# Hypergraph convolution, self-attention and a gated spectral filter layer with residuals

A Trainium2 kernel in raw Bass, and a series of changes to it. Each change is traced through the code, then its result is given.

The kernel normalises each row of `x`, builds a radius hypergraph from Gram matrices, applies the hypergraph convolution with batch norm and a gated activation, then runs softmax self-attention and a spectral filter whose length an expert choice masks. Each engine has its own straight-line program in one block, with the Python loops unrolled over batches, halves and filter groups. The tensor engine writes the PSUM banks `chainA`, `chainB`, `gbank` and the four-bank `quad`; the scalar and vector engines copy results out to SBUF, and Pool prepares masks and filter scaling. Warm-up matmuls from `keep_busy` write into banks between uses. Named semaphores order all traffic between engines, and `link`, `mark` and `settle` order dependent work inside the vector engine.

## The inputs

The reference program's inputs, by name, type and shape:

~~~text
x: float32 [4, 32, 16, 16]
L0_conv_W_fc: float32 [32, 32]
L0_conv_b_fc: float32 [32]
L0_conv_gamma: float32 [32]
L0_conv_beta: float32 [32]
L1_ffn_sigma: float32 [16]
L1_ffn_phi: float32 [1024, 16]
L1_ffn_M_u: float32 [4, 3, 32, 32]
L1_ffn_M_phi_plus: float32 [4, 16, 32, 32]
L1_ffn_M_phi_minus: float32 [4, 16, 32, 32]
L1_ffn_log_weights: float32 [4]
L1_ffn_gumbel: float32 [4]
~~~

## The kernel

This version passes the check below.

~~~python
from contextlib import ExitStack
import numpy as np
import concourse.bass as bass
from concourse import mybir
ALU = mybir.AluOpType
ACT = mybir.ActivationFunctionType
F32 = mybir.dt.float32
F16 = mybir.dt.float16
I32 = mybir.dt.int32
AX_X = mybir.AxisListType.X
RMAX = bass.bass_isa.ReduceOp.max
B, C, T = 4, 32, 256
P = B * C
HT = T // 2
NX = 4
K = 16
NTAU = 3
PH = P // C
PA = P // C
NM = T // PH
NS = NM // PA
NG = 4
EG = C // NG
PAD = PH
BN_EPS = 1e-5
GN_EPS = 1e-5
LN_EPS = 1e-5
RADIUS2 = 16.0 ** 2
USCALE = 256.0
PTOP = 16.0
TINY = 1e-15
IDENT, CENTER, SAME_C, REP_K = (n * P for n in range(4))
SIGN = 4 * P
COL32 = SIGN + 2
BMASK = COL32 + B
NCONST = BMASK + B * 6
P_WT, P_BIAS, P_GAMMA, P_BETA, P_SIGMA, P_LOGW, P_GUMBEL = 0, P, 2 * P, 2 * P + 1, 2 * P + 2, 2 * P + 3, 2 * P + 7
P_EXPERT = P_GUMBEL + NX
P_RANK = P_EXPERT + NX
NSMALL = P_RANK + NX
WARM_START, WARM_BN, WARM_Z, WARM_LN2, WARM_VAR = 7, 8, 5, 2, 3
def stu_hybrid_kernel(nc, x, consts, small, mfilt, phi, mu, out):
    with ExitStack() as ctx:
        def sb(name, shape, dt=F32):
            return ctx.enter_context(nc.sbuf_tensor(name, shape, dt))
        sems = {}
        def sem(name):
            if name not in sems:
                sems[name] = ctx.enter_context(nc.semaphore("s_" + name))
            return sems[name]
        bank = [ctx.enter_context(nc.psum_tensor(f"bank{i}", [P, 512], F32)) for i in range(4)]
        quad = ctx.enter_context(nc.psum_tensor("quad", [P, 4, 512], F32))
        chainA, chainB, gbank = bank[0], bank[1], (bank[2][:, :], bank[3][:, :])
        x_sb = sb("x_sb", [P, T])
        cst = sb("cst", [P, NCONST])
        ident16 = sb("ident16", [P, P], F16)
        sml = sb("sml", [P, NSMALL])
        m_sb = sb("m_sb", [P, C * C])
        phi_sb = sb("phi_sb", [P, T])
        phis = sb("phis", [P, T])
        mu_sb = sb("mu_sb", [P, NX, C])
        mumix = sb("mumix", [P, NX, C])
        mtap = sb("mtap", [P, C])
        halfblk = sb("halfblk", [P, B, P], F16)
        hq = sb("hq", [P, 2, T], F16)
        busy = sb("busy", [P, 512], F16)
        spare = sb("spare", [P, 8])
        cover = sb("cover", [P, NX])
        mask0 = sb("mask0", [P, T + PH * PA])
        maskp = sb("maskp", [P, T])
        eps = sb("eps", [P, 4])
        lg = sb("lg", [P, 6 * NX])
        tiny = sb("tiny", [P, 32])
        wsum = sb("wsum", [P, 2, NX])
        rw = sb("rw", [P, P])
        amaxp = sb("amaxp", [P, 1])
        amaxm = sb("amaxm", [P, 2])
        rowmax = sb("rowmax", [P, 1])
        mumax = sb("mumax", [P, NX])
        gmaxp = sb("gmaxp", [P, 1])
        gmaxm = sb("gmaxm", [P, 2])
        mst = sb("mst", [P, C, C], F16)
        phst = sb("phst", [P, T], F16)
        gh = sb("gh", [P, NM, C], F16)
        gl = sb("gl", [P, NM, C], F16)
        g0 = sb("g0", [P, C])
        st = sb("st", [P, 8])
        h = sb("h", [P, T])
        blk = sb("blk", [P, B, T])
        hsq = sb("hsq", [P, T])
        sqj = sb("sqj", [P, B, T])
        thr = sb("thr", [P, 2, B])
        hgraph = sb("hgraph", [P, B, 2, T])
        deg = sb("deg", [P, 2, B])
        rdeg = sb("rdeg", [P, 2, B])
        rdegb = sb("rdegb", [P, 2, B, C])
        rdegc = sb("rdegc", [P, T])
        xe = sb("xe", [P, 2, P])
        edgec = sb("edgec", [P, T])
        edget = sb("edget", [P, 2, B, C])
        conv = sb("conv", [P, T])
        bnst = sb("bnst", [P, B, 6])
        y = sb("y", [P, T])
        th = sb("th", [P, T])
        x1 = sb("x1", [P, T])
        xm = sb("xm", [P, T])
        sq = sb("sq", [P, T])
        std = sb("std", [P, 8])
        rstd = sb("rstd", [P, 8])
        rstdb = sb("rstdb", [P, 2, B, C])
        z = sb("z", [P, T])
        zt = sb("zt", [P, 2, B, C])
        e_sb = sb("e_sb", [P, B, 2, T])
        den = sb("den", [P, 2, B])
        o_sb = sb("o_sb", [P, T])
        t2 = sb("t2", [P, T])
        u32 = sb("u32", [P, T])
        u2 = sb("u2", [P, 2, PAD + T], F16)
        v2 = sb("v2", [P, 2, B, T], F16)
        yb = sb("yb", [P, B, T])
        res = sb("res", [P, T])
        ident = cst[:, IDENT:IDENT + P]
        logits, expl, soft, ranked, wts, onehot = (lg[:, n * NX:(n + 1) * NX] for n in range(6))
        lmax, lsum, smax, ws, sig, sc_m, isc, p2_m, sc_phi, p2_phi, lrec, bnd, fmax = \
            (tiny[:, n:n + 1] for n in range(13))
        mean, var, gstd, grstd = (st[:, n:n + 1] for n in range(4))
        bnaff = sb("bnaff", [P, 8])
        bstd, brstd, ba, bb, ba2, bb2 = (bnaff[:, n + 2:n + 3] for n in range(6))
        rs6 = sb("rs6", [P, 6])
        cs6 = sb("cs6", [P, 6])
        block = ctx.enter_context(nc.Block())
        mixbank = (gbank[0], quad[:, 1, :])
        gacc = (gbank[0], gbank[1], quad[:, 2, :], quad[:, 3, :])
        @block.sync
        def _(sp):
            sp.dma_start(x_sb[:, :], x).then_inc(sem("x_in"), 16)
            sp.dma_start(phi_sb[:, :], phi).then_inc(sem("phi_in"), 16)
            sp.dma_start(m_sb[:, :], mfilt).then_inc(sem("m_in"), 16)
            sp.dma_start(cst[:, :], consts).then_inc(sem("const_in"), 16)
            sp.dma_start(mu_sb[:, :, :], mu.rearrange("p (i f) -> p i f", i=NX)).then_inc(sem("mu_in"), 16)
            sp.wait_ge(sem("res"), 1)
            sp.dma_start(out, res[:, :]).then_inc(sem("out"), 16)
            sp.wait_ge(sem("out"), 16)
        @block.gpsimd
        def _(pool):
            step = [0]
            def link(ins):
                step[0] += 1
                ins.then_inc(sem("pool_step"), 1)
                pool.wait_ge(sem("pool_step"), step[0])
            link(pool.memset(halfblk[:, :, :], 0.0))
            for b in range(B):
                pool.memset(halfblk[32 * b:32 * b + 32, b, :], 0.5).then_inc(sem("halfblk"), 1)
            pool.wait_ge(sem("halfblk"), B)
            pool.memset(blk[:, :, :], 0.0).then_inc(sem("zero"), 1)
            pool.memset(u2[:, :, 0:PAD], 0.0).then_inc(sem("zero"), 1)
            pool.wait_ge(sem("amaxp"), 1)
            pool.wait_ge(sem("zero"), 2)
            pool.partition_all_reduce(gmaxp[:, :], amaxp[:, :], P, RMAX).then_inc(sem("gmaxp"), 1)
            pool.wait_ge(sem("const_in"), 16)
            pool.wait_ge(sem("scale_phi"), 1)
            pool.wait_ge(sem("gmaxp"), 1)
            link(pool.tensor_scalar(phis[:, :], phi_sb[:, :], sc_phi, 0.0, ALU.mult, ALU.add))
            link(pool.tensor_tensor(phis[:, :].rearrange("p (m s) -> p m s", s=2),
                                    phis[:, :].rearrange("p (m s) -> p m s", s=2),
                                    cst[:, SIGN:SIGN + 2].unsqueeze(1).broadcast_to([P, HT, 2]), ALU.mult))
            link(pool.tensor_scalar(phst[:, :], phis[:, :], 1.0, 0.0, ALU.mult, ALU.add))
            for g in (1, 3):
                r = slice(32 * g, 32 * g + 32)
                pool.tensor_tensor(phst[r, :], phis[r, :], phst[r, :], ALU.subtract).then_inc(sem("phst"), 1)
            pool.wait_ge(sem("amaxm"), 2)
            pool.wait_ge(sem("phst"), 2)
            pool.partition_all_reduce(gmaxm[:, :], amaxm[:, :], P, RMAX).then_inc(sem("gmaxm"), 1)
            pool.wait_ge(sem("mu_in"), 16)
            pool.wait_ge(sem("wts"), 1)
            pool.wait_ge(sem("gmaxm"), 1)
            link(pool.tensor_tensor(mumix[:, :, :], mu_sb[:, :, :], wts.unsqueeze(2).broadcast_to([P, NX, C]),
                                    ALU.mult))
            link(pool.tensor_tensor(mumix[:, 0:2, :], mumix[:, 0:2, :], mumix[:, 2:4, :], ALU.add))
            link(pool.tensor_tensor(mtap[:, :], mumix[:, 0, :], mumix[:, 1, :], ALU.add))
            pool.wait_ge(sem("scale_m"), 1)
            link(pool.tensor_scalar(mtap[:, :], mtap[:, :], sc_m, 0.0, ALU.mult, ALU.add))
            link(pool.tensor_scalar(mtap[:, :], mtap[:, :], sc_phi, 0.0, ALU.mult, ALU.add))
            pool.wait_ge(sem("onehot"), 1)
            link(pool.tensor_scalar(cover[:, :], onehot, isc, 0.0, ALU.mult, ALU.add))
            for i in range(1, NX):
                link(pool.tensor_tensor(cover[:, i:i + 1], cover[:, i:i + 1], cover[:, i - 1:i], ALU.add))
            link(pool.memset(mask0[:, :], 0.0))
            for i in range(NX):
                lo = 0 if i == NX - 1 else T >> (i + 1)
                seg = mask0[:, lo:T >> i]
                pool.tensor_scalar(seg, seg, cover[:, i:i + 1], 0.0, ALU.add, ALU.add).then_inc(sem("mask"), 1)
            pool.wait_ge(sem("mask"), NX)
            for a in range(PA):
                r = slice(32 * a, 32 * a + 32)
                pool.tensor_scalar(maskp[r, :], mask0[r, PH * a:PH * a + T], 1.0, 0.0, ALU.mult, ALU.add)\
                    .then_inc(sem("mask"), 1)
            for q in range(NG):
                pool.wait_ge(sem(f"g_low{q}"), 1)
            pool.wait_ge(sem("mask"), NX + PA)
            link(pool.tensor_tensor(g0[:, :], gh[:, 0, :], gl[:, 0, :], ALU.add))
            link(pool.tensor_tensor(g0[:, :], g0[:, :], mtap[:, :], ALU.add))
            link(pool.tensor_scalar(gh[:, 0, :], g0[:, :], 1.0, 0.0, ALU.mult, ALU.add))
            pool.tensor_tensor(gl[:, 0, :], g0[:, :], gh[:, 0, :], ALU.subtract).then_inc(sem("g_ready"), 1)
        @block.scalar
        def _(act):
            act.dma_start(sml[:, :], small).then_inc(sem("small_in"), 16)
            loads = []
            def tables(func):
                loads.append(func)
                act.activation(spare[:, len(loads) - 1:len(loads)], eps[:, 0:1], func)
            def g_high(q):
                act.wait_ge(sem("g_psum"), q + 1)
                act.activation(gh[:, :, EG * q:EG * q + EG].rearrange("p m e -> p e m"),
                               gacc[q].rearrange("p (e m) -> p e m", e=EG), ACT.Copy)\
                   .then_inc(sem(f"g_high{q}"), 1)
            act.wait_ge(sem("eps"), 1)
            tables(ACT.Sqrt)
            act.wait_ge(sem("gn_mv"), 1)
            act.activation(gstd, var, ACT.Sqrt, bias=eps[:, 0:1]).then_inc(sem("gn_std"), 1)
            act.wait_ge(sem("small_in"), 16)
            act.activation(sig, sml[:, P_SIGMA:P_SIGMA + 1], ACT.Sqrt).then_inc(sem("sig"), 1)
            act.wait_ge(sem("sig"), 1)
            act.activation(sig, sig, ACT.Sqrt).then_inc(sem("sig"), 1)
            act.wait_ge(sem("h"), 1)
            act.activation(hq[:, 0, :], h[:, :], ACT.Square).then_inc(sem("hsq_high"), 1)
            act.wait_ge(sem("zero"), 1)
            for b in (2, 3):
                r = slice(32 * b, 32 * b + 32)
                act.activation(blk[r, b, :], h[r, :], ACT.Copy).then_inc(sem("blk_a"), 1)
            act.wait_ge(sem("logits"), 1)
            act.activation(expl, ranked, ACT.Exp, accum_out=lsum).then_inc(sem("expl"), 1)
            for n, bk in enumerate((chainA, chainB)):
                act.wait_ge(sem("sqj_psum"), n + 1)
                act.activation(sqj[:, 2 * n:2 * n + 2, :], bk[:, :].rearrange("p (b t) -> p b t", b=2), ACT.Copy)\
                   .then_inc(sem("sqj"), 1)
            tables(ACT.Sqrt)
            act.wait_ge(sem("const_in"), 16)
            act.activation(ident16[:, :], ident, ACT.Copy).then_inc(sem("ident16"), 1)
            act.wait_ge(sem("edge_psum"), 1)
            act.activation(edgec[:, :], chainA[:, 0:T], ACT.Copy).then_inc(sem("edgec"), 1)
            act.wait_ge(sem("rdegc_psum"), 1)
            act.activation(rdegc[:, :], chainA[:, 0:T], ACT.Copy).then_inc(sem("rdegc"), 1)
            for n in range(2):
                act.wait_ge(sem("mix_psum"), n + 1)
                act.activation(mst[:, 16 * n:16 * n + 16, :], mixbank[n].rearrange("p (e d) -> p e d", d=C),
                               ACT.Copy).then_inc(sem("mst_high"), 1)
            act.wait_ge(sem("bn_mv"), 1)
            act.activation(bstd, bnaff[:, 1:2], ACT.Sqrt, bias=eps[:, 1:2]).then_inc(sem("bn_std"), 1)
            tables(ACT.Exp)
            act.wait_ge(sem("halves"), 1)
            act.activation(th[:, :], conv[:, :], ACT.Tanh, scale=ba2, bias=bb2).then_inc(sem("th"), 1)
            g_high(0)
            tables(ACT.Sqrt)
            act.wait_ge(sem("xm_psum"), 1)
            act.activation(sq[:, :], quad[:, 0, 0:T], ACT.Square).then_inc(sem("sq"), 1)
            act.wait_ge(sem("var_psum"), 1)
            act.activation(std[:, :], chainA[:, T:T + 2 * B], ACT.Sqrt, bias=eps[:, 2:3]).then_inc(sem("std"), 1)
            tables(ACT.Exp)
            for b in (2, 3):
                act.wait_ge(sem("z"), 1)
                r = slice(32 * b, 32 * b + 32)
                act.activation(blk[r, b, :], z[r, :], ACT.Copy).then_inc(sem("blk_a"), 1)
            g_high(2)
            g_high(3)
            act.wait_ge(sem("zt_psum"), 1)
            act.activation(zt[:, :, :, :].rearrange("p h b c -> p (h b c)"), chainB[:, 0:T], ACT.Copy)\
               .then_inc(sem("zt"), 1)
            for b in range(B):
                act.wait_ge(sem("scores"), b + 1)
                for n in range(2):
                    act.activation(e_sb[:, b, n, :], quad[:, b, n * T:(n + 1) * T], ACT.Exp,
                                   accum_out=den[:, n, b:b + 1]).then_inc(sem("exp"), 1)
            act.wait_ge(sem("av"), 1)
            act.activation(o_sb[:, :], chainA[:, 0:T], ACT.Copy).then_inc(sem("o"), 1)
            g_high(1)
            tables(ACT.Sqrt)
            act.wait_ge(sem("xm_psum"), 2)
            act.activation(sq[:, :], quad[:, 0, 0:T], ACT.Square).then_inc(sem("sq"), 1)
            act.wait_ge(sem("var_psum"), 2)
            act.activation(std[:, :], chainA[:, T:T + 2 * B], ACT.Sqrt, bias=eps[:, 3:4], scale=USCALE ** -2)\
               .then_inc(sem("std"), 1)
            for bk in range(3):
                act.wait_ge(sem("v_psum"), bk + 1)
                act.activation(v2[:, bk // 2, 2 * (bk % 2):2 * (bk % 2) + 2, :],
                               quad[:, bk, :].rearrange("p (b t) -> p b t", b=2), ACT.Copy).then_inc(sem("v"), 1)
        @block.tensor
        def _(pe):
            def g_psum(n):
                pe.wait_ge(sem("phst"), 2)
                pe.wait_ge(sem("mst_low"), n // 2 + 1)
                for e in range(EG):
                    for q in range(PH):
                        mm = pe.matmul(gacc[n][32 * q:32 * q + 32, NM * e:NM * e + NM],
                                       mst[:, EG * n + e, :], phst[:, q:T:PH], start=True, stop=True)
                mm.then_inc(sem("g_psum"), 1)
            def keep_busy(dst, count):
                for _ in range(count):
                    pe.matmul(dst, busy[:, 0:P], busy[:, :], start=True, stop=True)
            def turn(dst, src, signal):
                for n in range(2):
                    mm = pe.transpose(dst[:, n * P:(n + 1) * P], src[:, n * P:(n + 1) * P], ident)
                mm.then_inc(sem(signal), 1)
            def turn_rows(dst, rows, signal):
                for n in range(2):
                    for b in range(B):
                        mm = pe.matmul(dst[32 * b:32 * b + 32, n * P:(n + 1) * P],
                                       rows[:, n * B + b:n * B + b + 1].broadcast_to([P, C]), ident,
                                       start=True, stop=True)
                mm.then_inc(sem(signal), 1)
            def gram(b, src, signal, nth):
                if nth == 1 and b >= 2:
                    pe.wait_ge(sem(f"g_low{b}"), 1)
                if b < 2:
                    pe.wait_ge(sem("blk_v"), 2 * nth + b + 1)
                else:
                    pe.wait_ge(sem("blk_a"), 2 * nth + b - 1)
                for n in range(2):
                    mm = pe.matmul(quad[:, b, n * T:(n + 1) * T], blk[:, b, n * HT:(n + 1) * HT], src[:, :],
                                   start=True, stop=True)
                mm.then_inc(sem(signal), 1)
            def mix(n):
                pe.matmul(mixbank[n], rw[:, :], m_sb[:, 512 * n:512 * n + 512], start=True, stop=True)\
                  .then_inc(sem("mix_psum"), 1)
            def edge_sums(b):
                pe.wait_ge(sem("compare"), 2 * b + 2)
                for n in range(2):
                    mm = pe.matmul(chainA[32 * b:32 * b + 32, 0:T], xe[:, n, 32 * b:32 * b + 32], hgraph[:, b, n, :],
                                   start=(n == 0), stop=(n == 1))
                return mm
            pe.wait_ge(sem("busy"), 1)
            keep_busy(gbank[1], WARM_START)
            pe.wait_ge(sem("h"), 1)
            gram(0, h, "gram", 0)
            pe.wait_ge(sem("hsq_high"), 1)
            pe.wait_ge(sem("hsq_low"), 1)
            pe.wait_ge(sem("halfblk"), B)
            for b in range(B):
                for part in range(2):
                    mm = pe.matmul((chainA, chainB)[b // 2][:, (b % 2) * T:(b % 2) * T + T], halfblk[:, b, :],
                                   hq[:, part, :], start=(part == 0), stop=(part == 1))
                if b % 2:
                    mm.then_inc(sem("sqj_psum"), 1)
                if b == 1:
                    for n in range(2):
                        for part in range(2):
                            mm = pe.matmul(gbank[0][:, n * B:(n + 1) * B], hq[:, part, n * HT:(n + 1) * HT],
                                           halfblk[:, :, 0], start=(part == 0), stop=(part == 1))
                    mm.then_inc(sem("sqi_psum"), 1)
            gram(1, h, "gram", 0)
            pe.wait_ge(sem("small_in"), 16)
            for n in range(2):
                mm = pe.matmul(gbank[1][:, n * P:(n + 1) * P], h[:, n * HT:(n + 1) * HT], sml[:, P_WT:P_WT + P],
                               start=True, stop=True)
            mm.then_inc(sem("xe_psum"), 1)
            gram(2, h, "gram", 0)
            gram(3, h, "gram", 0)
            pe.wait_ge(sem("xe"), 1)
            pe.wait_ge(sem("sqj"), 1)
            for b in range(B):
                mm = edge_sums(b)
            mm.then_inc(sem("edge_psum"), 1)
            pe.wait_ge(sem("const_in"), 16)
            pe.wait_ge(sem("edgec"), 1)
            pe.wait_ge(sem("sqj"), 2)
            turn(chainB, edgec, "edget_psum")
            pe.wait_ge(sem("rdeg"), 1)
            turn_rows(chainA, rdeg[:, :, :].rearrange("p h b -> p (h b)"), "rdegc_psum")
            pe.wait_ge(sem("edget"), 1)
            for n in range(2):
                for b in range(B):
                    mm = pe.matmul(quad[32 * b:32 * b + 32, 0, 0:T], edget[:, n, b, :], hgraph[:, b, n, :],
                                   start=(n == 0), stop=(n == 1))
            mm.then_inc(sem("vert_psum"), 1)
            pe.wait_ge(sem("m_in"), 16)
            pe.wait_ge(sem("rw"), 1)
            pe.wait_ge(sem("thr"), 1)
            mix(0)
            mix(1)
            pe.wait_ge(sem("bnst"), 1)
            pe.matmul(chainB[:, 0:B * 6], cst[:, SAME_C:SAME_C + P], bnst[:, :, :].rearrange("p b s -> p (b s)"),
                      start=True, stop=True).then_inc(sem("bn_psum"), 1)
            g_psum(0)
            g_psum(1)
            pe.wait_ge(sem("bn_mv"), 1)
            keep_busy(chainB[:, :], WARM_BN)
            pe.wait_ge(sem("x1"), 1)
            pe.matmul(quad[:, 0, 0:T], cst[:, CENTER:CENTER + P], x1[:, :], start=True, stop=True)\
              .then_inc(sem("xm_psum"), 1)
            g_psum(2)
            def variance(n_th):
                pe.wait_ge(sem("sq"), n_th)
                for n in range(2):
                    mm = pe.matmul(chainA[:, T + n * B:T + (n + 1) * B], sq[:, n * P:(n + 1) * P], cst[:, COL32:COL32 + B],
                                   start=True, stop=True)
                mm.then_inc(sem("var_psum"), 1)
            variance(1)
            g_psum(3)
            pe.wait_ge(sem("rstd"), 1)
            turn_rows(chainA, rstd, "rstdc_psum")
            keep_busy(chainB[:, :], WARM_Z)
            pe.wait_ge(sem("z"), 1)
            gram(0, z, "scores", 1)
            turn(chainB, z, "zt_psum")
            for b in range(1, B):
                gram(b, z, "scores", 1)
            pe.wait_ge(sem("zt"), 1)
            for b in range(B):
                pe.wait_ge(sem("exp"), 2 * b + 2)
                for n in range(2):
                    mm = pe.matmul(chainA[32 * b:32 * b + 32, 0:T], zt[:, n, b, :], e_sb[:, b, n, :],
                                   start=(n == 0), stop=(n == 1))
            mm.then_inc(sem("av"), 1)
            pe.wait_ge(sem("rstd"), 2)
            turn_rows(chainB, rstd, "rden_psum")
            pe.wait_ge(sem("t2"), 1)
            pe.matmul(quad[:, 0, 0:T], cst[:, CENTER:CENTER + P], t2[:, :], start=True, stop=True)\
              .then_inc(sem("xm_psum"), 1)
            pe.matmul(chainB[:, 0:T], ident, t2[:, :], start=True, stop=False, skip_group_check=True)
            pe.wait_ge(sem("g_low1"), 1)
            keep_busy(gbank[1], WARM_LN2)
            variance(2)
            keep_busy(gbank[1], WARM_VAR)
            pe.wait_ge(sem("rstd"), 3)
            turn_rows(chainA, rstd, "rstdc_psum")
            pe.wait_ge(sem("ident16"), 1)
            pe.wait_ge(sem("zero"), 2)
            pe.wait_ge(sem("xm"), 2)
            def to_phases(part, signal):
                pe.wait_ge(sem(signal), 1)
                for b in range(B):
                    for q in range(PH):
                        mm = pe.matmul(quad[32 * q:32 * q + 32, 2 * part + b // 2, (b % 2) * T:(b % 2) * T + T],
                                       ident16[:, 32 * b:32 * b + 32], u2[:, part, PAD - q:PAD - q + T],
                                       start=True, stop=True)
                    if b % 2:
                        mm.then_inc(sem("v_psum"), 1)
            def convolve(pair, g, part, first=False, last=False):
                acc = gbank[pair].rearrange("p (b t) -> p b t", b=2)
                for s in range(NS):
                    lag = PH * PA * s
                    mm = pe.matmul(acc[:, :, lag:T], g[:, PA * s:PA * s + PA, :].rearrange("p a e -> p (a e)"),
                                   v2[:, part, 2 * pair:2 * pair + 2, 0:T - lag],
                                   start=(first and s == 0), stop=(last and s == NS - 1), skip_group_check=True)
                if last:
                    mm.then_inc(sem("stu_psum"), 1)
            to_phases(0, "u_high")
            pe.wait_ge(sem("g_ready"), 1)
            pe.wait_ge(sem("v"), 1)
            convolve(0, gl, 0, first=True)
            to_phases(1, "u_low")
            convolve(0, gh, 0)
            pe.wait_ge(sem("v"), 3)
            convolve(0, gh, 1, last=True)
            convolve(1, gl, 0, first=True)
            convolve(1, gh, 0)
            pe.wait_ge(sem("v_last"), 1)
            convolve(1, gh, 1, last=True)
            for a in range(PA):
                for b in range(B):
                    if a == 0 and b % 2 == 0:
                        pe.wait_ge(sem("stu"), b // 2 + 1)
                    mm = pe.matmul(chainB[32 * b:32 * b + 32, PH * a:T], ident[:, 32 * a:32 * a + 32],
                                   yb[:, b, 0:T - PH * a], start=False, stop=(a == PA - 1), skip_group_check=True)
            mm.then_inc(sem("back"), 1)
        @block.vector
        def _(dve):
            step = [0]
            def link(ins):
                step[0] += 1
                ins.then_inc(sem("dve_step"), 1)
                dve.wait_ge(sem("dve_step"), step[0])
            def mark(ins):
                step[0] += 1
                ins.then_inc(sem("dve_step"), 1)
            def settle():
                dve.wait_ge(sem("dve_step"), step[0])
            def g_low(q):
                dve.wait_ge(sem(f"g_high{q}"), 1)
                dve.tensor_tensor(gl[:, :, EG * q:EG * q + EG].rearrange("p m e -> p e m"),
                                  gacc[q].rearrange("p (e m) -> p e m", e=EG),
                                  gh[:, :, EG * q:EG * q + EG].rearrange("p m e -> p e m"),
                                  ALU.subtract).then_inc(sem(f"g_low{q}"), 1)
            def mst_low(n):
                dve.wait_ge(sem("mst_high"), n + 1)
                lower = mst[P // 2:P, 16 * n:16 * n + 16, :].rearrange("p e d -> p (e d)")
                dve.tensor_tensor(lower, mixbank[n][P // 2:P, :], lower, ALU.subtract).then_inc(sem("mst_low"), 1)
            def block_of(b, src):
                r = slice(32 * b, 32 * b + 32)
                dve.tensor_copy(blk[r, b, :], src[r, :]).then_inc(sem("blk_v"), 1)
            for n, v in enumerate((GN_EPS, BN_EPS, LN_EPS, LN_EPS * USCALE ** -2)):
                ins = dve.memset(eps[:, n:n + 1], v)
            ins.then_inc(sem("eps"), 1)
            dve.memset(busy[:, :], 1.0).then_inc(sem("busy"), 1)
            dve.wait_ge(sem("x_in"), 16)
            link(dve.bn_stats(rs6[:, :], x_sb[:, :]))
            dve.bn_aggr(st[:, 0:2], rs6[:, :]).then_inc(sem("gn_mv"), 1)
            dve.wait_ge(sem("gn_std"), 1)
            link(dve.reciprocal(grstd, gstd))
            dve.tensor_scalar(h[:, :], x_sb[:, :], mean, grstd, ALU.subtract, ALU.mult).then_inc(sem("h"), 1)
            dve.wait_ge(sem("h"), 1)
            dve.wait_ge(sem("zero"), 1)
            block_of(0, h)
            dve.tensor_tensor(hsq[:, :], h[:, :], h[:, :], ALU.mult).then_inc(sem("hsq"), 1)
            dve.wait_ge(sem("small_in"), 16)
            mark(dve.tensor_tensor(logits, sml[:, P_LOGW:P_LOGW + NX], sml[:, P_GUMBEL:P_GUMBEL + NX], ALU.add))
            dve.wait_ge(sem("hsq"), 1)
            dve.wait_ge(sem("hsq_high"), 1)
            dve.tensor_tensor(hq[:, 1, :], hsq[:, :], hq[:, 0, :], ALU.subtract).then_inc(sem("hsq_low"), 1)
            settle()
            mark(dve.reduce_max(lmax, logits, AX_X))
            block_of(1, h)
            settle()
            dve.tensor_scalar(ranked, logits, lmax, None, ALU.subtract).then_inc(sem("logits"), 1)
            dve.wait_ge(sem("phi_in"), 16)
            dve.tensor_reduce(amaxp[:, :], phi_sb[:, :], AX_X, ALU.max, apply_absolute_value=True)\
               .then_inc(sem("amaxp"), 1)
            dve.wait_ge(sem("m_in"), 16)
            mark(dve.tensor_reduce(rowmax[:, :], m_sb[:, :], AX_X, ALU.max, apply_absolute_value=True))
            dve.wait_ge(sem("gmaxp"), 1)
            mark(dve.tensor_scalar(bnd, gmaxp[:, :], TINY, None, ALU.max))
            dve.wait_ge(sem("sqi_psum"), 1)
            dve.tensor_scalar(thr[:, :, :].rearrange("p h b -> p (h b)"), gbank[0][:, 0:2 * B], -1.0, RADIUS2 / 2,
                              ALU.mult, ALU.add).then_inc(sem("thr"), 1)
            settle()
            mark(dve.tensor_scalar(p2_phi.bitcast(I32), bnd.bitcast(I32), 0x7F800000, None, ALU.bitwise_and))
            dve.wait_ge(sem("mu_in"), 16)
            mark(dve.tensor_reduce(mumax[:, :], mu_sb[:, :, :], AX_X, ALU.max, apply_absolute_value=True))
            def compare(b, n):
                dve.wait_ge(sem("sqj"), b // 2 + 1)
                dve.wait_ge(sem("gram"), b + 1)
                dve.scalar_tensor_tensor(out=hgraph[:, b, n, :], in0=quad[:, b, n * T:(n + 1) * T],
                                         scalar=thr[:, n, b:b + 1], in1=sqj[:, b, :],
                                         op0=ALU.add, op1=ALU.is_gt, accum_out=deg[:, n, b:b + 1])\
                   .then_inc(sem("compare"), 1)
            dve.wait_ge(sem("thr"), 1)
            compare(0, 0)
            settle()
            mark(dve.reciprocal(sc_phi, p2_phi))
            dve.wait_ge(sem("expl"), 1)
            mark(dve.reciprocal(lrec, lsum))
            compare(0, 1)
            settle()
            dve.tensor_scalar(sc_phi, sc_phi, PTOP / 2, None, ALU.mult).then_inc(sem("scale_phi"), 1)
            mark(dve.tensor_scalar(soft, expl, lrec, None, ALU.mult))
            dve.wait_ge(sem("xe_psum"), 1)
            dve.tensor_tensor(xe[:, :, :], gbank[1][:, 0:2 * P].rearrange("p (h f) -> p h f", h=2),
                              sml[:, P_BIAS:P_BIAS + P].unsqueeze(1).broadcast_to([P, 2, P]), ALU.add)\
               .then_inc(sem("xe"), 1)
            settle()
            mark(dve.reduce_max(smax, soft, AX_X))
            compare(1, 0)
            settle()
            mark(dve.scalar_tensor_tensor(out=ranked, in0=soft, scalar=smax, in1=sml[:, P_RANK:P_RANK + NX],
                                          op0=ALU.is_equal, op1=ALU.mult))
            compare(1, 1)
            settle()
            mark(dve.reduce_max(fmax, ranked, AX_X))
            compare(2, 0)
            settle()
            dve.tensor_scalar(onehot, ranked, fmax, None, ALU.is_equal).then_inc(sem("onehot"), 1)
            mark(dve.scalar_tensor_tensor(out=wts, in0=ranked, scalar=fmax, in1=soft,
                                          op0=ALU.is_equal, op1=ALU.subtract))
            compare(2, 1)
            settle()
            dve.tensor_tensor(wts, wts, soft, ALU.add).then_inc(sem("wts"), 1)
            compare(3, 0)
            dve.wait_ge(sem("wts"), 1)
            dve.wait_ge(sem("sig"), 2)
            settle()
            mark(dve.scalar_tensor_tensor(out=wsum[:, 0, :], in0=wts, scalar=sig, in1=sml[:, P_EXPERT:P_EXPERT + NX],
                                          op0=ALU.mult, op1=ALU.mult, accum_out=ws))
            dve.scalar_tensor_tensor(out=wsum[:, 1, :], in0=wts, scalar=1.0, in1=mumax[:, :],
                                     op0=ALU.mult, op1=ALU.mult, accum_out=amaxm[:, 1:2]).then_inc(sem("amaxm"), 1)
            compare(3, 1)
            settle()
            dve.tensor_tensor(amaxm[:, 0:1], rowmax[:, :], ws, ALU.mult).then_inc(sem("amaxm"), 1)
            dve.wait_ge(sem("compare"), 2 * B)
            link(dve.tensor_scalar(deg[:, :, :], deg[:, :, :], 1.0, None, ALU.max))
            dve.reciprocal(rdeg[:, :, :], deg[:, :, :]).then_inc(sem("rdeg"), 1)
            dve.wait_ge(sem("gmaxm"), 1)
            link(dve.tensor_tensor(bnd, gmaxm[:, 1:2], sc_phi, ALU.mult))
            link(dve.scalar_tensor_tensor(out=bnd, in0=bnd, scalar=1.0 / (16.0 * PTOP), in1=gmaxm[:, 0:1],
                                          op0=ALU.mult, op1=ALU.max))
            link(dve.tensor_scalar(bnd, bnd, TINY, None, ALU.max))
            link(dve.tensor_scalar(p2_m.bitcast(I32), bnd.bitcast(I32), 0x7F800000, None, ALU.bitwise_and))
            mark(dve.reciprocal(sc_m, p2_m))
            dve.wait_ge(sem("rdeg"), 1)
            dve.wait_ge(sem("edget_psum"), 1)
            dve.tensor_tensor(edget[:, :, :, :], chainB[:, 0:T].rearrange("p (h b c) -> p h b c", h=2, b=B),
                              rdeg[:, :, :].unsqueeze(3).broadcast_to([P, 2, B, C]), ALU.mult)\
               .then_inc(sem("edget"), 1)
            settle()
            mark(dve.tensor_scalar(sc_m, sc_m, PTOP / 2, None, ALU.mult))
            mark(dve.tensor_tensor(isc, p2_m, p2_phi, ALU.mult))
            settle()
            mark(dve.tensor_tensor(ws, ws, sc_m, ALU.mult))
            dve.tensor_scalar(isc, isc, 4.0 / PTOP ** 2 / USCALE, None, ALU.mult).then_inc(sem("scale_m"), 1)
            settle()
            dve.wait_ge(sem("const_in"), 16)
            dve.tensor_scalar(rw[:, :], cst[:, REP_K:REP_K + P], ws, None, ALU.mult).then_inc(sem("rw"), 1)
            dve.wait_ge(sem("vert_psum"), 1)
            dve.wait_ge(sem("rdegc"), 1)
            link(dve.tensor_tensor(conv[:, :], quad[:, 0, 0:T], rdegc[:, :], ALU.mult))
            link(dve.tensor_tensor(conv[:, :], conv[:, :], h[:, :], ALU.add))
            link(dve.bn_stats(cs6[:, :], conv[:, :]))
            dve.tensor_tensor(bnst[:, :, :], cst[:, BMASK:BMASK + B * 6].rearrange("p (b s) -> p b s", b=B),
                              cs6[:, :].unsqueeze(1).broadcast_to([P, B, 6]), ALU.mult).then_inc(sem("bnst"), 1)
            mst_low(0)
            dve.wait_ge(sem("bn_psum"), 1)
            dve.bn_aggr(bnaff[:, 0:2], chainB[:, 0:B * 6]).then_inc(sem("bn_mv"), 1)
            mst_low(1)
            dve.wait_ge(sem("bn_std"), 1)
            link(dve.reciprocal(brstd, bstd))
            link(dve.tensor_tensor(ba, brstd, sml[:, P_GAMMA:P_GAMMA + 1], ALU.mult))
            link(dve.scalar_tensor_tensor(out=bb, in0=ba, scalar=bnaff[:, 0:1], in1=sml[:, P_BETA:P_BETA + 1],
                                          op0=ALU.mult, op1=ALU.subtract))
            dve.tensor_scalar(ba2, ba, 0.5, None, ALU.mult)
            dve.tensor_scalar(bb2, bb, -0.5, None, ALU.mult).then_inc(sem("halves"), 1)
            dve.tensor_scalar(y[:, :], conv[:, :], ba, bb, ALU.mult, ALU.subtract).then_inc(sem("y"), 1)
            dve.wait_ge(sem("y"), 1)
            dve.wait_ge(sem("th"), 1)
            link(dve.scalar_tensor_tensor(out=th[:, :], in0=th[:, :], scalar=1.0, in1=y[:, :],
                                          op0=ALU.add, op1=ALU.mult))
            dve.scalar_tensor_tensor(out=x1[:, :], in0=th[:, :], scalar=0.5, in1=x_sb[:, :],
                                     op0=ALU.mult, op1=ALU.add).then_inc(sem("x1"), 1)
            g_low(0)
            dve.wait_ge(sem("sq"), 1)
            dve.tensor_copy(xm[:, :], quad[:, 0, 0:T]).then_inc(sem("xm"), 1)
            dve.wait_ge(sem("std"), 1)
            dve.reciprocal(rstd[:, :], std[:, :]).then_inc(sem("rstd"), 1)
            dve.wait_ge(sem("xm"), 1)
            dve.wait_ge(sem("rstdc_psum"), 1)
            dve.tensor_tensor(z[:, :], xm[:, :], chainA[:, 0:T], ALU.mult).then_inc(sem("z"), 1)
            dve.wait_ge(sem("z"), 1)
            block_of(0, z)
            block_of(1, z)
            g_low(2)
            g_low(3)
            dve.wait_ge(sem("exp"), 2 * B)
            dve.reciprocal(rstd[:, :], den[:, :, :].rearrange("p h b -> p (h b)")).then_inc(sem("rstd"), 1)
            dve.wait_ge(sem("o"), 1)
            dve.wait_ge(sem("rden_psum"), 1)
            link(dve.tensor_tensor(t2[:, :], chainB[:, 0:T], o_sb[:, :], ALU.mult))
            dve.tensor_tensor(t2[:, :], t2[:, :], x1[:, :], ALU.add).then_inc(sem("t2"), 1)
            g_low(1)
            dve.wait_ge(sem("sq"), 2)
            dve.tensor_copy(xm[:, :], quad[:, 0, 0:T]).then_inc(sem("xm"), 1)
            dve.wait_ge(sem("std"), 2)
            dve.reciprocal(rstd[:, :], std[:, :]).then_inc(sem("rstd"), 1)
            dve.wait_ge(sem("xm"), 2)
            dve.wait_ge(sem("rstdc_psum"), 2)
            uh, ul = (u2[:, n, PAD:PAD + T] for n in range(2))
            dve.tensor_tensor(uh, xm[:, :], chainA[:, 0:T], ALU.mult).then_inc(sem("u_high"), 1)
            link(dve.tensor_tensor(u32[:, :], xm[:, :], chainA[:, 0:T], ALU.mult))
            dve.tensor_tensor(ul, u32[:, :], uh, ALU.subtract).then_inc(sem("u_low"), 1)
            dve.wait_ge(sem("v_psum"), 4)
            dve.tensor_copy(v2[:, 1, 2:4, :], quad[:, 3, :].rearrange("p (b t) -> p b t", b=2))\
               .then_inc(sem("v_last"), 1)
            dve.wait_ge(sem("mask"), NX + PA)
            for pair in range(2):
                dve.wait_ge(sem("stu_psum"), pair + 1)
                dve.tensor_tensor(yb[:, 2 * pair:2 * pair + 2, :], gbank[pair].rearrange("p (b t) -> p b t", b=2),
                                  maskp[:, :].unsqueeze(1).broadcast_to([P, 2, T]), ALU.mult).then_inc(sem("stu"), 1)
            dve.wait_ge(sem("back"), 1)
            dve.tensor_copy(res[:, :], chainB[:, 0:T]).then_inc(sem("res"), 1)
def constants():
    p = np.arange(P)
    group, chan = p // C, p % C
    same_group = group[:, None] == group[None, :]
    same_chan = chan[:, None] == chan[None, :]
    k = p % K
    minus = (p // K) % 2
    c = np.zeros((P, NCONST))
    c[:, IDENT:IDENT + P] = np.eye(P)
    c[:, CENTER:CENTER + P] = (same_chan - 1.0 / C) * same_group
    c[:, SAME_C:SAME_C + P] = same_chan
    c[:, REP_K:REP_K + P] = (k[:, None] == k[None, :]) & (minus[:, None] == minus[None, :])
    c[:, SIGN] = 1.0
    c[:, SIGN + 1] = 1.0 - 2.0 * minus
    c[:, COL32:COL32 + B] = (group[:, None] == np.arange(B)) / C
    c[:, BMASK:BMASK + B * 6] = np.repeat(group[:, None] == np.arange(B), 6, axis=1)
    return c.astype(np.float32)
def kernel(x, L0_conv_W_fc, L0_conv_b_fc, L0_conv_gamma, L0_conv_beta, L1_ffn_sigma, L1_ffn_phi, L1_ffn_M_u,
           L1_ffn_M_phi_plus, L1_ffn_M_phi_minus, L1_ffn_log_weights, L1_ffn_gumbel):
    import concourse.bacc as bacc
    from concourse.bass_utils import run_bass_kernel_spmd
    as_np = np.asarray
    small = np.zeros((P, NSMALL), np.float32)
    for b in range(B):
        small[32 * b:32 * b + 32, P_WT + 32 * b:P_WT + 32 * b + 32] = as_np(L0_conv_W_fc).T
    small[:, P_BIAS:P_BIAS + P] = np.tile(as_np(L0_conv_b_fc), B)
    small[:, P_GAMMA] = np.tile(as_np(L0_conv_gamma), B)
    small[:, P_BETA] = np.tile(as_np(L0_conv_beta), B)
    small[:, P_SIGMA] = np.tile(as_np(L1_ffn_sigma), P // K)
    small[:, P_LOGW:P_LOGW + NX] = as_np(L1_ffn_log_weights)
    small[:, P_GUMBEL:P_GUMBEL + NX] = as_np(L1_ffn_gumbel)
    small[:, P_EXPERT:P_EXPERT + NX] = np.repeat(np.eye(NX), P // NX, axis=0)
    small[:, P_RANK:P_RANK + NX] = np.arange(NX, 0, -1)
    mfilt = np.stack([as_np(L1_ffn_M_phi_plus), as_np(L1_ffn_M_phi_minus)], 1).transpose(0, 1, 2, 4, 3).reshape(P, C * C)
    phi4 = np.tile(as_np(L1_ffn_phi)[:T].T, (P // K, 1))
    mu = as_np(L1_ffn_M_u)
    mu4 = np.zeros((PH, C, NX, C), np.float32)
    mu4[:NTAU] = mu.transpose(1, 2, 0, 3)
    ins = {
        "in_x": np.ascontiguousarray(as_np(x)).reshape(P, T),
        "in_consts": constants(),
        "in_small": small,
        "in_mfilt": np.ascontiguousarray(mfilt),
        "in_phi": np.ascontiguousarray(phi4),
        "in_mu": mu4.reshape(P, NX * C),
    }
    nc = bacc.Bacc("TRN2", target_bir_lowering=False, num_devices=1)
    aps = [nc.dram_tensor(n, a.shape, mybir.dt.from_np(a.dtype), kind="ExternalInput").ap() for n, a in ins.items()]
    out = nc.dram_tensor("out", (P, T), F32, kind="ExternalOutput").ap()
    stu_hybrid_kernel(nc, *aps, out)
    r = run_bass_kernel_spmd(nc, [ins], core_ids=[0])
    return r.results[0]["out"].reshape(B, C, 16, 16)
~~~

## The check

Each version is built for the chip and then run in the instruction-level simulator with its race detector on. The run must end, and the outputs must be finite and agree with the reference within bounds. A version can fail by a data race (a PSUM bank conflict among them), a semaphore race, a deadlock, NaN or inf, wrong values, a read of memory that it has not written, or a refusal by the build. The simulator fills memory that was never written with NaN and refuses most reads of bytes that still belong to an earlier tile.

## Change 1, to the kernel above

~~~diff
--- before.py
+++ after.py
@@ -364,7 +364,6 @@
             pe.wait_ge(sem("edgec"), 1)
             pe.wait_ge(sem("sqj"), 2)
             turn(chainB, edgec, "edget_psum")
-            pe.wait_ge(sem("rdeg"), 1)
             turn_rows(chainA, rdeg[:, :, :].rearrange("p h b -> p (h b)"), "rdegc_psum")
             pe.wait_ge(sem("edget"), 1)
             for n in range(2):
~~~

The change deletes the tensor engine's wait on `rdeg` ahead of the `turn_rows` call that writes the spread reciprocals into `chainA`. Two things are to be checked: whether the remaining waits order the vector engine's write of `rdeg` before `turn_rows` reads it, and whether `chainA` has been fully read into `edgec` before `turn_rows` overwrites it.

`dve.reciprocal(rdeg[:, :, :], deg[:, :, :]).then_inc(sem("rdeg"), 1)` writes `rdeg`, and `turn_rows` reads its eight columns as matmul operands. The newest vector-engine signal the tensor engine has waited for by then is in `edge_sums(3)`: `compare` at 2 * 3 + 2 = 8, whose eighth increment comes from `compare(3, 1)`. Behind `compare(3, 1)` the vector engine still issues the multiply into `amaxm`, the in-place maximum on `deg`, and only then the reciprocal. The waits left in between are `const_in`, a DMA, and `edgec` and `sqj`, scalar-engine copies of PSUM results; `edgec` follows `edge_psum`, the tensor engine's own signal.

For `chainA`, the scalar engine's copy into `edgec` raises `edgec` on completion, and `pe.wait_ge(sem("edgec"), 1)` stands ahead of `turn_rows`. That overwrite is ordered.

The read of `rdeg` is not: its order reaches `compare(3, 1)`, three instructions short of the writer. The Trainium skill's page on the architecture says engines run in parallel and synchronise only through semaphores, so the matmul can read `rdeg` before the reciprocal has written it.

Verdict: it fails with a data race.

Result: the version failed with a data race.

~~~text
RaceCondition: Single-core race (core 0)
READ(rdeg) without proper synchronization with prior op WRITE(rdeg) which is DVE instruction #46, but this READ is only synchronized with DVE instructions through #43.
Prior Instruction I-776 : DVE Reciprocal wait:S[s_dve_step]>=17 out=[dt.float32@rdeg_set:[[8, 128], [1, 8]]] in=[dt.float32@deg_set:[[8, 128], [1, 8]]]  update:S[s_rdeg]++1
Current Instruction I-277 :  PE Matmult out=[dt.float32@bank0_set:[[512, 32], [1, 128]]] in=[dt.float32@cst_set:[[542, 128], [1, 128]], dt.float32@rdeg_set:[[8, 128], [0, 32]]] start_tensor_calc=True stop_tensor_calc=True tile_size=(128, 32) tile_position=(0, 0) 
~~~

## Change 2, to the kernel above

~~~diff
--- before.py
+++ after.py
@@ -396,8 +396,8 @@
                 mm.then_inc(sem("var_psum"), 1)
             variance(1)
             g_psum(3)
-            pe.wait_ge(sem("rstd"), 1)
-            turn_rows(chainA, rstd, "rstdc_psum")
+            pe.wait_ge(sem("rstdb"), 1)
+            turn(chainA, rstdb[:, :, :, :].rearrange("p h b c -> p (h b c)"), "rstdc_psum")
             keep_busy(chainB[:, :], WARM_Z)
             pe.wait_ge(sem("z"), 1)
             gram(0, z, "scores", 1)
@@ -411,8 +411,8 @@
                     mm = pe.matmul(chainA[32 * b:32 * b + 32, 0:T], zt[:, n, b, :], e_sb[:, b, n, :],
                                    start=(n == 0), stop=(n == 1))
             mm.then_inc(sem("av"), 1)
-            pe.wait_ge(sem("rstd"), 2)
-            turn_rows(chainB, rstd, "rden_psum")
+            pe.wait_ge(sem("rstdb"), 2)
+            turn(chainB, rstdb[:, :, :, :].rearrange("p h b c -> p (h b c)"), "rden_psum")
             pe.wait_ge(sem("t2"), 1)
             pe.matmul(quad[:, 0, 0:T], cst[:, CENTER:CENTER + P], t2[:, :], start=True, stop=True)\
               .then_inc(sem("xm_psum"), 1)
@@ -421,8 +421,8 @@
             keep_busy(gbank[1], WARM_LN2)
             variance(2)
             keep_busy(gbank[1], WARM_VAR)
-            pe.wait_ge(sem("rstd"), 3)
-            turn_rows(chainA, rstd, "rstdc_psum")
+            pe.wait_ge(sem("rstdb"), 3)
+            turn(chainA, rstdb[:, :, :, :].rearrange("p h b c -> p (h b c)"), "rstdc_psum")
             pe.wait_ge(sem("ident16"), 1)
             pe.wait_ge(sem("zero"), 2)
             pe.wait_ge(sem("xm"), 2)
@@ -625,10 +625,15 @@
             dve.scalar_tensor_tensor(out=x1[:, :], in0=th[:, :], scalar=0.5, in1=x_sb[:, :],
                                      op0=ALU.mult, op1=ALU.add).then_inc(sem("x1"), 1)
             g_low(0)
+            def spread(src):
+                link(dve.reciprocal(rstd[:, :], src))
+                dve.tensor_copy(rstdb[:, :, :, :],
+                                rstd[:, :].rearrange("p (h b) -> p h b", h=2).unsqueeze(3).broadcast_to([P, 2, B, C]))\
+                   .then_inc(sem("rstdb"), 1)
             dve.wait_ge(sem("sq"), 1)
             dve.tensor_copy(xm[:, :], quad[:, 0, 0:T]).then_inc(sem("xm"), 1)
             dve.wait_ge(sem("std"), 1)
-            dve.reciprocal(rstd[:, :], std[:, :]).then_inc(sem("rstd"), 1)
+            spread(std[:, :])
             dve.wait_ge(sem("xm"), 1)
             dve.wait_ge(sem("rstdc_psum"), 1)
             dve.tensor_tensor(z[:, :], xm[:, :], chainA[:, 0:T], ALU.mult).then_inc(sem("z"), 1)
@@ -637,17 +642,17 @@
             block_of(1, z)
             g_low(2)
             g_low(3)
+            g_low(1)
             dve.wait_ge(sem("exp"), 2 * B)
-            dve.reciprocal(rstd[:, :], den[:, :, :].rearrange("p h b -> p (h b)")).then_inc(sem("rstd"), 1)
+            spread(den[:, :, :].rearrange("p h b -> p (h b)"))
             dve.wait_ge(sem("o"), 1)
             dve.wait_ge(sem("rden_psum"), 1)
             link(dve.tensor_tensor(t2[:, :], chainB[:, 0:T], o_sb[:, :], ALU.mult))
             dve.tensor_tensor(t2[:, :], t2[:, :], x1[:, :], ALU.add).then_inc(sem("t2"), 1)
-            g_low(1)
             dve.wait_ge(sem("sq"), 2)
             dve.tensor_copy(xm[:, :], quad[:, 0, 0:T]).then_inc(sem("xm"), 1)
             dve.wait_ge(sem("std"), 2)
-            dve.reciprocal(rstd[:, :], std[:, :]).then_inc(sem("rstd"), 1)
+            spread(std[:, :])
             dve.wait_ge(sem("xm"), 2)
             dve.wait_ge(sem("rstdc_psum"), 2)
             uh, ul = (u2[:, n, PAD:PAD + T] for n in range(2))
~~~

The change spreads `rstd` into `rstdb` on the vector engine, transposes that with `turn` instead of calling `turn_rows`, and moves `g_low(1)` ahead of the `exp` wait. Two things are to be checked: whether `g_high(1)` can complete without anything the vector engine issues after `g_low(1)`, and whether each `turn` has finished reading `rstdb` before the next `spread` overwrites it.

On the scalar engine `g_high(1)` stands behind the `exp` loop, the `av` wait and the copy into `o_sb`. The loop takes `scores` up to 4, for which the tensor engine waits on `blk_v` and `blk_a` up to 4 and on `g_low2` and `g_low3`. The vector engine issues `block_of(0, z)`, `block_of(1, z)`, `g_low(2)` and `g_low(3)` ahead of the moved `g_low(1)`; the scalar engine issues its `blk` copies, `g_high(2)` and `g_high(3)` ahead of the loop. `av` takes `zt` and eight `exp`, and the `rstdb` wait at 2 comes after it. So `g_high(1)` completes and releases `g_low(1)` without the second `spread`.

Each `spread` raises `rstdb` once; the turns wait for 1, 2 and 3. The first turn's last transpose raises `rstdc_psum`, awaited before the multiply into `z`, ahead of the second `spread`. The second raises `rden_psum`, awaited before `t2`, ahead of the third. Each overwrite therefore follows the read. The transpose puts `rstd` column n * 4 + b on partitions 32b to 32b + 31, the layout `turn_rows` gave.

Verdict: it passes the check.

Result: the version passed the check.

## Change 3, on top of change 2

~~~diff
--- before.py
+++ after.py
@@ -237,6 +237,9 @@
             tables(ACT.Sqrt)
             act.wait_ge(sem("const_in"), 16)
             act.activation(ident16[:, :], ident, ACT.Copy).then_inc(sem("ident16"), 1)
+            act.wait_ge(sem("rdeg"), 1)
+            act.activation(rdegb[:, :, :, :], rdeg[:, :, :].unsqueeze(3).broadcast_to([P, 2, B, C]), ACT.Copy)\
+               .then_inc(sem("rdegb"), 1)
             act.wait_ge(sem("edge_psum"), 1)
             act.activation(edgec[:, :], chainA[:, 0:T], ACT.Copy).then_inc(sem("edgec"), 1)
             act.wait_ge(sem("rdegc_psum"), 1)
@@ -271,9 +274,10 @@
                 for n in range(2):
                     act.activation(e_sb[:, b, n, :], quad[:, b, n * T:(n + 1) * T], ACT.Exp,
                                    accum_out=den[:, n, b:b + 1]).then_inc(sem("exp"), 1)
+                if b == 1:
+                    g_high(1)
             act.wait_ge(sem("av"), 1)
             act.activation(o_sb[:, :], chainA[:, 0:T], ACT.Copy).then_inc(sem("o"), 1)
-            g_high(1)
             tables(ACT.Sqrt)
             act.wait_ge(sem("xm_psum"), 2)
             act.activation(sq[:, :], quad[:, 0, 0:T], ACT.Square).then_inc(sem("sq"), 1)
@@ -300,13 +304,6 @@
             def turn(dst, src, signal):
                 for n in range(2):
                     mm = pe.transpose(dst[:, n * P:(n + 1) * P], src[:, n * P:(n + 1) * P], ident)
-                mm.then_inc(sem(signal), 1)
-            def turn_rows(dst, rows, signal):
-                for n in range(2):
-                    for b in range(B):
-                        mm = pe.matmul(dst[32 * b:32 * b + 32, n * P:(n + 1) * P],
-                                       rows[:, n * B + b:n * B + b + 1].broadcast_to([P, C]), ident,
-                                       start=True, stop=True)
                 mm.then_inc(sem(signal), 1)
             def gram(b, src, signal, nth):
                 if nth == 1 and b >= 2:
@@ -364,8 +361,8 @@
             pe.wait_ge(sem("edgec"), 1)
             pe.wait_ge(sem("sqj"), 2)
             turn(chainB, edgec, "edget_psum")
-            pe.wait_ge(sem("rdeg"), 1)
-            turn_rows(chainA, rdeg[:, :, :].rearrange("p h b -> p (h b)"), "rdegc_psum")
+            pe.wait_ge(sem("rdegb"), 1)
+            turn(chainA, rdegb[:, :, :, :].rearrange("p h b c -> p (h b c)"), "rdegc_psum")
             pe.wait_ge(sem("edget"), 1)
             for n in range(2):
                 for b in range(B):
@@ -382,8 +379,6 @@
                       start=True, stop=True).then_inc(sem("bn_psum"), 1)
             g_psum(0)
             g_psum(1)
-            pe.wait_ge(sem("bn_mv"), 1)
-            keep_busy(chainB[:, :], WARM_BN)
             pe.wait_ge(sem("x1"), 1)
             pe.matmul(quad[:, 0, 0:T], cst[:, CENTER:CENTER + P], x1[:, :], start=True, stop=True)\
               .then_inc(sem("xm_psum"), 1)
~~~

The change has the scalar engine build `rdegb` for `turn`, moves `g_high(1)` into the `exp` loop, and removes `turn_rows` and the `bn_mv` wait with its `keep_busy`. Two things are to be checked: whether `rdeg` can be signalled without any later scalar-engine work, and whether the remaining waits order `bn_aggr`'s read of `chainB` before the tensor engine's next write there.

`rdeg` is raised by the reciprocal behind `dve.wait_ge(sem("compare"), 2 * B)`. Up to there the vector engine takes `gn_std`, `hsq_high`, `expl`, `sig` at 2 and `sqj` at 2 from the scalar engine, all issued ahead of `act.wait_ge(sem("rdeg"), 1)`. The `gram` count of 4 needs `blk_a` at 2, also issued earlier, and precedes the tensor engine's `edgec` wait. The new wait clears, the `edgec` copy follows, and `turn` waits for `rdegb` at 1, raised once. The moved `g_high(1)` needs `g_psum` at 2, signalled before any `scores`, so the `exp` loop runs on.

`bn_aggr` reads `chainB[:, 0:B * 6]` and raises `bn_mv`. The scalar engine waits for that before `bstd`; the vector engine waits for `bn_std` before the chain that ends in `x1`. The tensor engine still has `pe.wait_ge(sem("x1"), 1)`, and its next write to `chainB` is `keep_busy(chainB[:, :], WARM_Z)`, after that wait. The work between goes to `quad`, `gbank` and `chainA`. The read is finished before the write.

Verdict: it passes the check.

Result: the version passed the check.

## Change 4, to the kernel above

~~~diff
--- before.py
+++ after.py
@@ -237,6 +237,9 @@
             tables(ACT.Sqrt)
             act.wait_ge(sem("const_in"), 16)
             act.activation(ident16[:, :], ident, ACT.Copy).then_inc(sem("ident16"), 1)
+            act.wait_ge(sem("rdeg"), 1)
+            act.activation(rdegb[:, :, :, :], rdeg[:, :, :].unsqueeze(3).broadcast_to([P, 2, B, C]), ACT.Copy)\
+               .then_inc(sem("rdegb"), 1)
             act.wait_ge(sem("edge_psum"), 1)
             act.activation(edgec[:, :], chainA[:, 0:T], ACT.Copy).then_inc(sem("edgec"), 1)
             act.wait_ge(sem("rdegc_psum"), 1)
@@ -271,9 +274,10 @@
                 for n in range(2):
                     act.activation(e_sb[:, b, n, :], quad[:, b, n * T:(n + 1) * T], ACT.Exp,
                                    accum_out=den[:, n, b:b + 1]).then_inc(sem("exp"), 1)
+                if b == 1:
+                    g_high(1)
             act.wait_ge(sem("av"), 1)
             act.activation(o_sb[:, :], chainA[:, 0:T], ACT.Copy).then_inc(sem("o"), 1)
-            g_high(1)
             tables(ACT.Sqrt)
             act.wait_ge(sem("xm_psum"), 2)
             act.activation(sq[:, :], quad[:, 0, 0:T], ACT.Square).then_inc(sem("sq"), 1)
~~~

The change adds a scalar-engine copy of `rdeg` into `rdegb` ahead of the `edgec` copy, and moves `g_high(1)` into the `exp` loop after `b == 1`. Two things are to be checked: whether the vector engine can signal `rdeg` without any scalar-engine work queued behind the new wait, and whether `gbank[1]` keeps the `g_psum(1)` result until both `g_high(1)` and `g_low(1)` have read it.

The vector engine raises `rdeg` after `compare` reaches 8. On the way it takes `gn_std`, `hsq_high`, `expl`, `sig` at 2 and `sqj` at 2 from the scalar engine, each issued ahead of `act.wait_ge(sem("rdeg"), 1)`. From the tensor engine it takes `sqi_psum`, `xe_psum` and `gram` up to 4, which need `hsq_high` and `blk_a` at 2 and come before `pe.wait_ge(sem("edgec"), 1)`. So no signal queued behind the new wait is needed: it clears, `rdegb` is written, and the `edgec` copy follows. `turn_rows` still waits for both `edgec` and `rdeg`.

`g_psum(1)` fills `gbank[1]` and raises `g_psum` to 2, the count the moved `g_high(1)` waits for; this happens before the tensor engine issues any `scores`, so the `exp` loop does not stall. `g_low(1)` still follows `t2` and waits for `g_high1`. The tensor engine's next write to that bank is `keep_busy(gbank[1], WARM_LN2)`, behind `pe.wait_ge(sem("g_low1"), 1)`. Both reads precede it, and Pool's change to `gh` waits for all four `g_low` signals.

Verdict: it passes the check.

Result: the version passed the check.
